# A change to a kernel

A Trainium2 kernel in Tile for eight cores. Each change is traced through the code before it is run; then its result is given, and at the end why.

## The inputs

From the reference program:

~~~python
kernel_name = 'mk_conv_preact_d4_conv_nhwc256_4b056c'
~~~

The reference program's inputs, by name, type and shape, before any split over the cores:

~~~text
x: bfloat16 [16, 64, 64, 256]
L0_conv_embeddings: bfloat16 [256, 1024]
L1_conv_Wf: bfloat16 [256, 32]
L1_conv_bf: bfloat16 [32]
L1_conv_Wg: bfloat16 [256, 32]
L1_conv_bg: bfloat16 [32]
L1_conv_Wh: bfloat16 [256, 256]
L1_conv_bh: bfloat16 [256]
L2_conv_w1: bfloat16 [256]
L2_conv_b1: bfloat16 [1]
L2_conv_w2: bfloat16 [256]
L2_conv_b2: bfloat16 [1]
L2_conv_w3: bfloat16 [256]
L2_conv_b3: bfloat16 [1]
L3_conv_w_qkv: bfloat16 [256, 384]
L3_conv_w_out: bfloat16 [128, 256]
L3_conv_b_out: bfloat16 [256]
L3_conv_gamma: bfloat16 [256]
L3_conv_beta: bfloat16 [256]
~~~

## The kernel

This version passes the check below.

~~~python
from concourse import bass, mybir
from concourse.libnrt import get_dma_mask_from_physical, logical_to_physical_core_id, PhysicalAddress, TRN2_NUM_CORES_PER_NODE
from concourse.masks import make_identity
F32 = mybir.dt.float32
BF = mybir.dt.bfloat16
U32 = mybir.dt.uint32
ALU = mybir.AluOpType
ACT = mybir.ActivationFunctionType
AX = mybir.AxisListType
NSM = 2
NG = 8
NT = 4
NK = NG * NT
T = 512
C = 256
KC = 1024
WARM = 48
GROUPS = [list(range(8))]
def input_shard_spec():
    return {"x": (("core_a", "core_b", "hbm"), None, None, None)}
def block_diagonal(nc, mask, size):
    nc.gpsimd.memset(mask, 0.0)
    pattern = [[-size, 128 // size], [0, size]]
    nc.gpsimd.affine_select(out=mask, in_=mask, compare_op=ALU.is_gt, fill=1.0, base=1 - size, pattern=pattern,
                            channel_multiplier=1)
    nc.gpsimd.affine_select(out=mask, in_=mask, compare_op=ALU.is_ge, fill=0.0, base=0, pattern=pattern,
                            channel_multiplier=1)
def kernel(tc, ins, outs):
    nc = tc.nc
    V, S, G, PE = nc.vector, nc.scalar, nc.gpsimd, nc.tensor
    out = outs[0]
    with (
        tc.sbuf_pool(name="const", bufs=1) as cp,
        tc.sbuf_pool(name="work", bufs=2) as wp,
        tc.psum_pool(name="pss", bufs=2) as pss,
        tc.psum_pool(name="psm", bufs=3) as psm,
        tc.psum_pool(name="psf", bufs=1) as psf,
        tc.tile_pool(name="dram", bufs=1, space=bass.MemoryType.DRAM) as dp,
        tc.manual_schedule(engines={mybir.EngineType.PE, mybir.EngineType.Activation, mybir.EngineType.DVE, mybir.EngineType.Pool}),
    ):
        def mm(shape, dt=F32):
            return psm.tile(shape, dt, name="mm", tag="mm")
        emb = cp.tile([128, 2, KC], BF, name="emb")
        xs = []
        for s in range(NSM):
            xs.append([cp.tile([128, NT, C], BF, name=f"x{s}_{g}") for g in range(NG)])
        def load(s, gs):
            xin = ins["x"][s].rearrange("a b c -> (a b) c").rearrange("(g t p) c -> g p t c", p=128, t=NT)
            for g in gs:
                nc.sync.dma_start(out=xs[s][g][:], in_=xin[g])
        nc.scalar.dma_start(out=emb[:], in_=ins["L0_conv_embeddings"].rearrange("(k p) n -> p k n", p=128))
        load(0, range(NG))
        onesb = cp.tile([128, 128], BF, name="onesb")
        V.memset(onesb[:], 1.0)
        halff = cp.tile([128, 128], F32, name="halff")
        V.memset(halff[:], -0.5)
        mhalf = cp.tile([128, 16], F32, name="mhalf")
        V.memset(mhalf[:], -0.5)
        ident = cp.tile([128, 128], BF, name="ident")
        make_identity(nc, ident[:])
        bd8 = cp.tile([128, 128], F32, name="bd8")
        block_diagonal(nc, bd8[:], 8)
        bgrp = cp.tile([128, 128], F32, name="bgrp")
        G.tensor_scalar(bgrp[:], bd8[:], 1.0 / (8 * 4096), None, ALU.mult)
        def copy(eng, o, i):
            if eng == "v":
                V.tensor_copy(o, i)
            else:
                S.copy(o, i)
        def new_sg():
            return wp.tile([128, NG, 4], F32, name="sg", bufs=3)
        def square(xt, eng, early=False):
            sq = wp.tile([128, NT, C], BF, name="e", bufs=3) if early else wp.tile([128, NT, C], BF, name="sq", bufs=2)
            if eng == "s":
                S.activation(sq[:], xt[:], ACT.Square)
            else:
                (V if eng == "v" else G).tensor_tensor(sq[:], xt[:], xt[:], ALU.mult)
            return sq
        def sums(sg, g, xt, sq, ceng="v"):
            st = mm([128, 2, 2, WARM])
            for k, src in enumerate((xt, sq)):
                for ch in range(2):
                    for t in range(NT):
                        PE.matmul(st[:, ch, k, :], src[:, t, ch * 128:(ch + 1) * 128], onesb[:, 0:WARM],
                                  start=t == 0, stop=t == NT - 1)
            copy(ceng, sg[:, g, :], st[:, :, :, 0:1].rearrange("p b c o -> p (b c o)"))
        nse = cp.tile([128, KC], F32, name="nse")
        tab = dp.tile([KC, C], BF, name="tab")
        def code_norms(h):
            esq = wp.tile([128, 2, 512], F32, name="sc", bufs=3)
            (G if h == 0 else V).tensor_tensor(esq[:], emb[:, :, h * 512:(h + 1) * 512], emb[:, :, h * 512:(h + 1) * 512], ALU.mult)
            yield
            V.tensor_tensor(esq[:, 0, :], esq[:, 0, :], esq[:, 1, :], ALU.add)
            yield
            ps = mm([128, 512])
            PE.matmul(ps[:], halff[:], esq[:, 0, :], start=True, stop=True)
            yield
            S.copy(nse[:, h * 512:(h + 1) * 512], ps[:])
            yield
        def code_table():
            tabs = wp.tile([128, 8, C], BF, name="sc", bufs=3)
            for kb in range(0, 8, 2):
                ps = mm([128, 2, C], BF)
                for k in range(2):
                    for ch in range(2):
                        PE.transpose(ps[:, k, ch * 128:(ch + 1) * 128], emb[:, ch, (kb + k) * 128:(kb + k + 1) * 128], ident[:])
                S.copy(tabs[:, kb:kb + 2, :], ps[:])
            nc.sync.dma_start(out=tab[:, :].rearrange("(k p) c -> p k c", p=128), in_=tabs[:])
        sg0 = new_sg()
        norms = [code_norms(h) for h in range(2)]
        next(norms[0])
        sq0 = {}
        for g in range(NG + 1):
            if g < NG:
                sq0[g] = square(xs[0][g], "vs"[g % 2])
            if g >= 1:
                sums(sg0, g - 1, xs[0][g - 1], sq0.pop(g - 1))
            if g in (3, 5, 6, 7):
                next(norms[0], None)
            if g in (2, 3, 6, 7):
                next(norms[1], None)
        wfg = cp.tile([128, 2, 64], BF, name="wfg")
        wh0 = wp.tile([128, NT, C], BF, name="h", bufs=3)
        w3 = cp.tile([128, 2, 3], BF, name="w3")
        wqkv = cp.tile([128, 2, 384], BF, name="wqkv")
        wout = cp.tile([128, C], BF, name="wout")
        bfg = cp.tile([64, 1], BF, name="bfg")
        bhb = cp.tile([128, C], BF, name="bhb")
        b3 = cp.tile([128, 3], BF, name="b3")
        gam = cp.tile([128, C], BF, name="gam")
        bet = cp.tile([128, C], BF, name="bet")
        brow0 = cp.tile([1, C], BF, name="brow0")
        wh = cp.tile([128, 2, C], BF, name="wh")
        bh = cp.tile([128, 2, C], F32, name="bh")
        b3f = cp.tile([128, 3], F32, name="b3f")
        bfgf = cp.tile([64, 1], F32, name="bfgf")
        wcat = cp.tile([128, 2 * C], BF, name="wcat")
        wmean = cp.tile([128, 1], F32, name="wmean")
        brow = cp.tile([1, 2 * C], BF, name="brow")
        btmp = cp.tile([1, C], F32, name="btmp")
        bmean = cp.tile([1, 1], F32, name="bmean")
        identf = cp.tile([128, 128], F32, name="identf")
        onesf = cp.tile([128, 128], F32, name="onesf")
        bd32 = cp.tile([128, 128], F32, name="bd32")
        attn = [cp.tile([128, NT, 128], BF, name=f"attn{i}") for i in range(2)]
        zcol = [cp.tile([128, NK, 128], BF, name=f"zcol{i}") for i in range(2)]
        vext = [cp.tile([128, NT, 130], BF, name=f"vext{i}") for i in range(2)]
        def load_weights():
            with nc.allow_non_contiguous_dma(reason="small weight vectors"):
                q = nc.sync
                q.dma_start(out=wfg[:, :, 0:32], in_=ins["L1_conv_Wf"].rearrange("(k p) n -> p k n", p=128))
                q.dma_start(out=wfg[:, :, 32:64], in_=ins["L1_conv_Wg"].rearrange("(k p) n -> p k n", p=128))
                q.dma_start(out=wh0[:, 0:2, :], in_=ins["L1_conv_Wh"].rearrange("(k p) n -> p k n", p=128))
                q.dma_start(out=wqkv[:], in_=ins["L3_conv_w_qkv"].rearrange("(k p) n -> p k n", p=128))
                q.dma_start(out=wout[:], in_=ins["L3_conv_w_out"][:, :])
                for i in range(3):
                    q.dma_start(out=w3[:, :, i:i + 1], in_=ins[f"L2_conv_w{i + 1}"].rearrange("(k p o) -> p k o", p=128, o=1))
                    q.dma_start(out=b3[:, i:i + 1], in_=ins[f"L2_conv_b{i + 1}"].rearrange("(o n) -> o n", o=1).to_broadcast([128, 1]))
                q.dma_start(out=bfg[0:32, :], in_=ins["L1_conv_bf"].rearrange("(n o) -> n o", o=1))
                q.dma_start(out=bfg[32:64, :], in_=ins["L1_conv_bg"].rearrange("(n o) -> n o", o=1))
                for t, n in ((bhb, "L1_conv_bh"), (gam, "L3_conv_gamma"), (bet, "L3_conv_beta")):
                    q.dma_start(out=t[:], in_=ins[n].rearrange("(o n) -> o n", o=1).to_broadcast([128, C]))
                q.dma_start(out=brow0[:], in_=ins["L3_conv_b_out"].rearrange("(o n) -> o n", o=1))
        def pool_consts():
            for a in zcol + attn:
                G.memset(a[:], 0.0)
            for a in vext:
                G.memset(a[:, :, 128:130], 1.0)
            make_identity(nc, identf[:])
            G.memset(onesf[:], 1.0)
            block_diagonal(nc, bd32[:], 32)
            G.tensor_scalar(bd32[:], bd32[:], 32.0 ** -0.5, None, ALU.mult)
        def weight_consts():
            G.tensor_scalar(wh[:], wh0[:, 0:2, :], 0.5, None, ALU.mult)
            for i in range(2):
                G.tensor_scalar(bh[:, i, :], bhb[:], 0.5, None, ALU.mult)
            G.tensor_copy(b3f[:], b3[:])
            G.tensor_copy(bfgf[:], bfg[:])
            yield
            wtmp = wp.tile([128, C], F32, name="th", bufs=2)
            V.tensor_reduce(wmean[:], wout[:], AX.X, ALU.add)
            V.tensor_scalar(wmean[:], wmean[:], -1.0 / C, None, ALU.mult)
            G.tensor_scalar(wtmp[:], wout[:], wmean[:], None, ALU.add)
            G.tensor_copy(wcat[:, 0:C], wtmp[:])
            G.tensor_tensor(wcat[:, C:], wtmp[:], gam[:], ALU.mult)
            yield
            V.tensor_reduce(bmean[:], brow0[:], AX.X, ALU.add)
            V.tensor_scalar(bmean[:], bmean[:], -1.0 / C, None, ALU.mult)
            G.tensor_scalar(btmp[:], brow0[:], bmean[:], 0.25, ALU.add, ALU.mult)
            G.tensor_copy(brow[:, 0:C], btmp[:])
            G.tensor_tensor(brow[:, C:], btmp[:], gam[0:1, :], ALU.mult)
            yield
        def stat(sg, g, xt, eng, lag, ceng="v", early=False):
            sq = square(xt, eng, early)
            for _ in range(lag):
                yield
            sums(sg, g, xt, sq, ceng)
            yield
        def stat_fin(d, key, sg):
            gp = mm([128, 4])
            sf = wp.tile([128, 4], F32, name="sf")
            V.tensor_reduce(sf[:], sg[:].rearrange("p g k -> p k g"), AX.X, ALU.add)
            PE.matmul(gp[:], bgrp[:], sf[:], start=True, stop=True)
            mv = wp.tile([128, 2, 2], F32, name="mv", bufs=4)
            V.tensor_copy(mv[:].rearrange("p a b -> p (a b)"), gp[:])
            rs = wp.tile([128, 2], F32, name="rs", bufs=4)
            nm = wp.tile([128, 2], F32, name="nm", bufs=4)
            V.tensor_tensor(rs[:], mv[:, :, 0], mv[:, :, 0], ALU.mult)
            V.tensor_tensor(rs[:], mv[:, :, 1], rs[:], ALU.subtract)
            V.tensor_scalar(rs[:], rs[:], 0.0, 1e-5, ALU.max, ALU.add)
            G.tensor_tensor(rs[:], rs[:], mhalf[:, 0:2], ALU.pow)
            yield
            V.scalar_tensor_tensor(nm[:], mv[:, :, 0], -1.0, rs[:], ALU.mult, ALU.mult)
            d[key] = (rs, nm)
            yield
        def normT(xt, rn, eng, hold=None, big=False):
            rs, nm = rn
            ps = pss.tile([128, 2, T], BF, name="sp", tag="sp") if big else mm([128, 2, T], BF)
            for ch in range(2):
                for t in range(NT):
                    PE.transpose(ps[:, ch, t * 128:(t + 1) * 128], xt[:, t, ch * 128:(ch + 1) * 128], ident[:])
            if hold:
                u = wp.tile([128, 2, T], BF, name="uh", bufs=19)
            else:
                u = wp.tile([128, 2, T], BF, name="uT", bufs=2)
            for ch in range(2):
                if eng[ch] == "v":
                    V.tensor_scalar(u[:, ch, :], ps[:, ch, :], rs[:, ch:ch + 1], nm[:, ch:ch + 1], ALU.mult, ALU.add)
                else:
                    S.activation(u[:, ch, :], ps[:, ch, :], ACT.Identity, bias=nm[:, ch:ch + 1], scale=rs[:, ch:ch + 1])
            return u
        def l0_index(d):
            if "pend" in d:
                xt, t, m, sc = d.pop("pend")
                ix = wp.tile([128, 8], U32, name="ix", bufs=4)
                V.max_index(ix[:], m[:, 1:2].to_broadcast([128, 8]), sc[:])
                G.indirect_dma_start(out=xt[:, t, :], out_offset=None, in_=tab[:, :],
                                     in_offset=bass.IndirectOffsetOnAxis(ap=ix[:, 0:1], axis=0), compute_op=ALU.add)
        def l0_chunk(d, xt, g, wide, sq_eng, u_eng):
            if g == 0:
                d["u0"] = normT(xt[0], d["rn0"], u_eng)
                yield
            u = d["u0"]
            for t in range(NT):
                sc = wp.tile([128, KC], F32, name="sc", bufs=3)
                m = wp.tile([128, 2], F32, name="m", bufs=4)
                big = pss.tile([128, 2, T], F32, name="sp", tag="sp") if wide else None
                for h in range(2):
                    ps = big[:, h, :] if wide else mm([128, 512])[:]
                    for ch in range(2):
                        PE.matmul(ps, u[:, ch, t * 128:(t + 1) * 128], emb[:, ch, h * 512:(h + 1) * 512],
                                  start=ch == 0, stop=ch == 1)
                    if not wide:
                        V.tensor_tensor_reduce(sc[:, h * 512:(h + 1) * 512], ps, nse[:, h * 512:(h + 1) * 512], 1.0,
                                               -3.0e38 if h == 0 else m[:, 0:1], ALU.add, ALU.max, accum_out=m[:, h:h + 1])
                    if h == 0:
                        if t == 1 and g < NG - 1:
                            d["u0"] = normT(xt[g + 1], d["rn0"], u_eng)
                        if t == 1 and g > 1:
                            sums(d["s1"], g - 2, xt[g - 2], d["sq1"][g - 2], "s" if wide else "v")
                    yield
                if wide:
                    V.tensor_tensor_reduce(sc[:], big[:].rearrange("p a b -> p (a b)"), nse[:], 1.0, -3.0e38,
                                           ALU.add, ALU.max, accum_out=m[:, 1:2])
                l0_index(d)
                d["pend"] = (xt[g], t, m, sc)
                if t == 2 and g > 0:
                    d["sq1"].append(square(xt[g - 1], sq_eng))
                yield
        def l0_end(d, xt, eng):
            g = NG - 1
            l0_index(d)
            yield
            yield
            yield
            sums(d["s1"], g - 1, xt[g - 1], d["sq1"][g - 1])
            sq = square(xt[g], eng)
            yield
            yield
            yield
            sums(d["s1"], g, xt[g], sq)
            yield
        def l1_chunk(d, xt, g, wide, u_eng, sq_eng):
            u = normT(xt[g], d["rn1"], u_eng, hold=wide)
            yield
            if not wide:
                yield
            fg = wp.tile([32, 2, T], BF, name="fg", bufs=2)
            ps = mm([64, T])
            for ch in range(2):
                PE.matmul(ps[:], wfg[:, ch, :], u[:, ch, :], start=ch == 0, stop=ch == 1)
            S.activation(fg[:, 0, :], ps[0:32, :], ACT.Identity, bias=bfgf[0:32, :])
            V.tensor_scalar(fg[:, 1, :], ps[32:64, :], bfgf[32:64, :], None, ALU.add)
            if not wide:
                yield
            h = wp.tile([128, NT, C], BF, name="h", bufs=3)
            big = pss.tile([128, NT, C], F32, name="sp", tag="sp") if wide else None
            for tp in range(2):
                ps = big[:, 2 * tp:2 * tp + 2, :] if wide else mm([128, 2, C])[:]
                for t in range(2):
                    for ch in range(2):
                        PE.matmul(ps[:, t, :], u[:, ch, (2 * tp + t) * 128:(2 * tp + t + 1) * 128], wh[:, ch, :],
                                  start=ch == 0, stop=ch == 1)
                if not wide:
                    V.tensor_tensor(h[:, 2 * tp:2 * tp + 2, :], ps, bh[:], ALU.add)
                    yield
            if wide:
                V.tensor_tensor(h[:], big[:], bh[:, 0:1, :].to_broadcast([128, NT, C]), ALU.add)
                yield
            sp = mm([128, NT, 64])
            for t in range(NT):
                for r in range(2):
                    o = t * 128 + r * 64
                    PE.matmul(sp[r * 64:(r + 1) * 64, t, :], fg[:, 1, o:o + 64], fg[:, 0, o:o + 64], start=True, stop=True)
            at = attn[g % 2]
            for r in range(2):
                sl = slice(r * 64, (r + 1) * 64)
                th = wp.tile([128, NT, 64], F32, name="th", bufs=2) if r == 0 else th
                S.activation(th[sl], sp[sl, :, :], ACT.Tanh, scale=0.5)
                G.tensor_scalar(at[sl, :, sl], th[sl], 1.0, None, ALU.add)
            yield
            if not wide:
                yield
            big = pss.tile([128, NT, C], F32, name="sp", tag="sp") if wide else None
            for tp in range(2):
                ps = big[:, 2 * tp:2 * tp + 2, :] if wide else mm([128, 2, C])[:]
                for k in range(2):
                    t = 2 * tp + k
                    PE.matmul(ps[:, k, :], at[:, t, :], h[:, t, :], start=True, stop=True)
                if not wide:
                    V.tensor_tensor(xt[g][:, 2 * tp:2 * tp + 2, :], ps, xt[g][:, 2 * tp:2 * tp + 2, :], ALU.add)
                    yield
            if wide:
                V.tensor_tensor(xt[g][:], big[:], xt[g][:], ALU.add)
                yield
            yield from stat(d["s2"], g, xt[g], sq_eng, 2 if wide else 4, early=wide)
        def pr_chunk(d, xt, g, u_eng):
            u = normT(xt[g], d["rn2"], u_eng, hold="u2")
            d["u2"].append(u)
            yield
            pp = mm([128, NT, 4])
            for t in range(NT):
                for ch in range(2):
                    PE.matmul(pp[:, t, 0:3], u[:, ch, t * 128:(t + 1) * 128], w3[:, ch, :], start=ch == 0, stop=ch == 1)
            V.tensor_tensor(d["av"][:, g * NT:(g + 1) * NT, :], pp[:, :, 0:3],
                            b3f[:].unsqueeze(1).to_broadcast([128, NT, 3]), ALU.add)
            yield
        def l2_prep(d, s):
            av = d["av"]
            gm = wp.tile([128, 2], F32, name="gm")
            V.tensor_reduce(gm[:, 0:1], av[:, :, 0], AX.X, ALU.max)
            V.tensor_reduce(gm[:, 1:2], av[:, :, 0], AX.X, ALU.min)
            V.tensor_scalar(gm[:, 1:2], gm[:, 1:2], -1.0, None, ALU.mult)
            ncl = zcol[0]
            V.memset(ncl[:, :, 6:9], 1.0)
            ra = wp.tile([128, NK, 1], F32, name="ra")
            a0 = av[:, :, 0:1]
            V.tensor_copy(ncl[:, :, 0:3], a0.to_broadcast([128, NK, 3]))
            V.tensor_tensor(ra[:], a0, ncl[:, :, 0:1], ALU.subtract)
            V.tensor_copy(ncl[:, :, 3:5], ra[:].to_broadcast([128, NK, 2]))
            V.tensor_tensor(ncl[:, :, 5:6], ra[:], ncl[:, :, 3:4], ALU.subtract)
            yield
            pt = mm([2, 128])
            PE.transpose(pt[:], gm[:], identf[:])
            g4 = wp.tile([2, 1], F32, name="g4")
            V.tensor_reduce(g4[:], pt[:], AX.X, ALU.max)
            d4 = wp.tile([2, 2], F32, name="d4")
            V.tensor_scalar(d4[:], identf[0:2, 0:2], g4[:], None, ALU.mult)
            nr = wp.tile([128, NK, 128], BF, name="nr")
            d["nr"] = nr
            for h in range(4):
                pn = mm([128, 8, 128], BF)
                for j in range(8):
                    PE.transpose(pn[:, j, :], ncl[:, 8 * h + j, :], ident[:])
                copy("sv"[h % 2], nr[:, 8 * h:8 * h + 8, :], pn[:])
                yield
            pb = mm([128, 2])
            PE.matmul(pb[:], onesf[0:2, :], d4[:], start=True, stop=True)
            ex = wp.tile([128, 2], F32, name="ex")
            V.tensor_copy(ex[:], pb[:])
            tcq = wp.tile([128, NK, 2], F32, name="tcq")
            V.tensor_copy(tcq[:, :, 0], av[:, :, 1])
            pm = wp.tile([128, NK], F32, name="pm")
            V.tensor_scalar(pm[:], av[:, :, 1], ex[:, 0:1], -1.0, ALU.mult, ALU.mult)
            V.scalar_tensor_tensor(tcq[:, :, 1], av[:, :, 1], ex[:, 1:2], pm[:], ALU.mult, ALU.min)
            mcl = zcol[1]
            mc6 = mcl[:, :, 0:12].rearrange("p n (k j) -> p n k j", j=6)
            rt = wp.tile([128, NK, 2], F32, name="rt")
            V.tensor_copy(mc6[:, :, :, 0], tcq[:])
            V.tensor_tensor(rt[:], tcq[:], mc6[:, :, :, 0], ALU.subtract)
            V.tensor_copy(mc6[:, :, :, 1], rt[:])
            V.tensor_tensor(mc6[:, :, :, 2], rt[:], mc6[:, :, :, 1], ALU.subtract)
            V.tensor_copy(mcl[:, :, 3:5], mcl[:, :, 0:2])
            V.tensor_copy(mcl[:, :, 5:6], mcl[:, :, 0:1])
            xcf = wp.tile([128, NK * 4 + WARM], BF, name="xc")
            xc = xcf[:, 0:NK * 4].rearrange("p (n k) -> p n k", k=4)
            V.memset(xcf[:, NK * 4:], 0.0)
            V.tensor_copy(xc[:, :, 0:1], av[:, :, 2:3])
            V.tensor_tensor(xc[:, :, 1:2], av[:, :, 2:3], xc[:, :, 0:1], ALU.subtract)
            V.memset(xc[:, :, 2:4], 1.0)
            d["xc"] = xcf
            yield
            d["mr"] = []
            for g in range(NG):
                pq = mm([128, T], BF)
                for t in range(NT):
                    PE.transpose(pq[:, t * 128:(t + 1) * 128], mcl[:, g * NT + t, :], ident[:])
                mr = wp.tile([128, T], BF, name="mr", bufs=11)
                copy("vs"[g % 2] if s == 0 else "v", mr[:], pq[:])
                d["mr"].append(mr)
                if g == 0 or s == 1:
                    yield
            yield
        def l2_sim(d, g, i):
            sp = pss.tile([128, 2, T], F32, name="sp", tag="sp")
            j, jj = divmod(i, 2)
            for k in range(2):
                q = 2 * jj + k
                PE.matmul(sp[:, k, :], d["nr"][:, NT * j + q, :], d["mr"][g][:], start=True, stop=True)
            return sp
        def l2_exp(sp):
            e = wp.tile([128, 2, T], BF, name="e", bufs=3)
            S.activation(e[:], sp[:], ACT.Exp)
            return e
        def l2_red(d, fp, e, i):
            j, jj = divmod(i, 2)
            for k in range(2):
                q = 2 * jj + k
                for mb in range(NT):
                    first = i == 0 and k == 0 and mb == 0
                    last = i == 15 and k == 1 and mb == NT - 1
                    PE.matmul(fp[:, mb, :], e[:, k, mb * 128:(mb + 1) * 128], d["xc"][:, 4 * (NT * j + q):4 * (NT * j + q) + WARM],
                              start=first, stop=last, skip_group_check=True)
        def l2_tail(d, xt, u, g, fs, sq_eng):
            nu = wp.tile([128, NT], F32, name="nu")
            V.tensor_tensor(nu[:], fs[:, :, 0], fs[:, :, 1], ALU.add)
            V.reciprocal(fs[:, :, 2], fs[:, :, 2])
            V.tensor_tensor(nu[:], nu[:], fs[:, :, 2], ALU.mult)
            yield
            gt = wp.tile([128, NT], F32, name="gt")
            S.activation(gt[:], nu[:], ACT.Tanh, scale=0.5)
            yield
            V.tensor_scalar(gt[:], gt[:], 0.5, 0.5, ALU.mult, ALU.add)
            for tp in range(2):
                ps = mm([128, 2, C])
                for k in range(2):
                    t = 2 * tp + k
                    for ch in range(2):
                        PE.matmul(ps[:, k, ch * 128:(ch + 1) * 128], u[:, ch, t * 128:(t + 1) * 128], ident[:],
                                  start=True, stop=True)
                for k in range(2):
                    t = 2 * tp + k
                    V.scalar_tensor_tensor(xt[:, t, :], ps[:, k, :], gt[:, t:t + 1], xt[:, t, :], ALU.mult, ALU.add)
                yield
            yield from stat(d["s3"], g, xt, sq_eng, 7 if sq_eng == "g" else 3)
        def xadd(xt, g):
            G.tensor_tensor(xt[g][:], xt[g][:], bet[:].unsqueeze(1).to_broadcast([128, NT, C]), ALU.add)
        def p1_chunk(d, xt, g, u_eng, wide):
            u = normT(xt[g], d["rn3"], u_eng, hold="u3", big=wide)
            d["u3"].append(u)
            if not wide or g < NG - 2:
                xadd(xt, g)
            yield
            kt = mm([128, T])
            for ch in range(2):
                PE.matmul(kt[:], wqkv[:, ch, 128:256], u[:, ch, :], start=ch == 0, stop=ch == 1)
            V.tensor_reduce(d["kmx"][:, g:g + 1], kt[:], AX.X, ALU.max)
            yield
        def kfin(d):
            km = wp.tile([128, 1], BF, name="km")
            V.tensor_reduce(km[:], d["kmx"][:], AX.X, ALU.max)
            kf = wp.tile([128, 1], F32, name="kf")
            V.tensor_copy(kf[:], km[:])
            nd = wp.tile([128, 128], BF, name="nd")
            V.tensor_scalar(nd[:], ident[:], kf[:], -1.0, ALU.mult, ALU.mult)
            d["nd"] = nd
            yield
        def p2_wide(d, xt, g):
            u, nd, acc = d["u3"][g], d["nd"], d["acc"]
            qk = pss.tile([128, 2, T], F32, name="sp", tag="sp")
            for t in range(NT):
                for ch in range(2):
                    PE.matmul(qk[:, 0, t * 128:(t + 1) * 128], u[:, ch, t * 128:(t + 1) * 128], wqkv[:, ch, 0:128], start=ch == 0, stop=ch == 1)
            for t in range(NT):
                for ch in range(2):
                    PE.matmul(qk[:, 1, t * 128:(t + 1) * 128], u[:, ch, t * 128:(t + 1) * 128], wqkv[:, ch, 128:256], start=ch == 0, stop=False)
                PE.matmul(qk[:, 1, t * 128:(t + 1) * 128], onesb[:], nd[:], start=False, stop=True)
            qp = qk[:, 0, :].rearrange("p (a b) -> p a b", b=32)
            qm = wp.tile([128, NT * 4, 1], F32, name="qm")
            V.tensor_reduce(qm[:, :, 0], qp, AX.X, ALU.max)
            qd = wp.tile([128, NT * 4, 32], F32, name="qd")
            V.tensor_tensor(qd[:], qp, qm[:].to_broadcast([128, NT * 4, 32]), ALU.subtract)
            yield
            vp = mm([128, NT, 128])
            for t in range(NT):
                for ch in range(2):
                    PE.matmul(vp[:, t, :], u[:, ch, t * 128:(t + 1) * 128], wqkv[:, ch, 256:384], start=ch == 0, stop=ch == 1)
            qe = wp.tile([128, NT * 4, 32], BF, name="qe")
            S.activation(qe[:], qd[:], ACT.Exp)
            ke = wp.tile([128, NT, 128], BF, name="ke")
            S.activation(ke[:].rearrange("p t k -> p (t k)"), qk[:, 1, :], ACT.Exp)
            ve = vext[g % 2]
            V.tensor_copy(ve[:, :, 0:128], vp[:])
            qs = wp.tile([128, NT * 4, 1], F32, name="qs")
            V.tensor_reduce(qs[:, :, 0], qe[:], AX.X, ALU.add)
            V.reciprocal(qs[:], qs[:])
            qn = wp.tile([128, NT * 4, 32], BF, name="qn")
            G.tensor_tensor(qn[:], qe[:], qs[:].to_broadcast([128, NT * 4, 32]), ALU.mult)
            yield
            for t in range(NT):
                PE.matmul(acc[:], ke[:, t, :], ve[:, t, 0:129], start=g == 0 and t == 0, stop=g == NG - 1 and t == NT - 1,
                          skip_group_check=True)
            pq = mm([128, T], BF)
            qf = qn[:].rearrange("p (t h) d -> p t (h d)", t=NT)
            for t in range(NT):
                PE.transpose(pq[:, t * 128:(t + 1) * 128], qf[:, t, :], ident[:])
            qt = wp.tile([128, T], BF, name="qt", bufs=NG)
            S.copy(qt[:], pq[:])
            d["qt"].append(qt)
            yield
        def p2_chunk(d, g):
            u, nd, acc = d["u3"][g], d["nd"], d["acc"]
            qp = mm([128, NT * 4, 32])
            for t in range(NT):
                for ch in range(2):
                    PE.matmul(qp[:, 4 * t:4 * t + 4, :], u[:, ch, t * 128:(t + 1) * 128], wqkv[:, ch, 0:128], start=ch == 0, stop=ch == 1)
            qm = wp.tile([128, NT * 4, 1], F32, name="qm")
            V.tensor_reduce(qm[:, :, 0], qp[:], AX.X, ALU.max)
            qd = wp.tile([128, NT * 4, 32], F32, name="qd")
            V.tensor_tensor(qd[:], qp[:], qm[:].to_broadcast([128, NT * 4, 32]), ALU.subtract)
            yield
            yield
            kp = mm([128, NT, 128])
            for t in range(NT):
                for ch in range(2):
                    PE.matmul(kp[:, t, :], u[:, ch, t * 128:(t + 1) * 128], wqkv[:, ch, 128:256], start=ch == 0, stop=False)
                PE.matmul(kp[:, t, :], onesb[:], nd[:], start=False, stop=True)
            qe = wp.tile([128, NT * 4, 32], BF, name="qe")
            S.activation(qe[:], qd[:], ACT.Exp)
            ke = wp.tile([128, NT, 128], BF, name="ke")
            S.activation(ke[:], kp[:], ACT.Exp)
            yield
            vp = mm([128, NT, 128])
            for t in range(NT):
                for ch in range(2):
                    PE.matmul(vp[:, t, :], u[:, ch, t * 128:(t + 1) * 128], wqkv[:, ch, 256:384], start=ch == 0, stop=ch == 1)
            ve = vext[g % 2]
            copy("v", ve[:, :, 0:128], vp[:])
            qs = wp.tile([128, NT * 4, 1], F32, name="qs")
            V.tensor_reduce(qs[:, :, 0], qe[:], AX.X, ALU.add)
            V.reciprocal(qs[:], qs[:])
            qn = wp.tile([128, NT * 4, 32], BF, name="qn")
            G.tensor_tensor(qn[:], qe[:], qs[:].to_broadcast([128, NT * 4, 32]), ALU.mult)
            yield
            yield
            cx = mm([128, 129])
            for t in range(NT):
                PE.matmul(cx[:], ke[:, t, :], ve[:, t, 0:129], start=t == 0, stop=t == NT - 1)
            if g == 0:
                V.tensor_copy(acc[:], cx[:])
            else:
                V.tensor_tensor(acc[:], cx[:], acc[:], ALU.add)
            yield
            pq = mm([128, T], BF)
            qf = qn[:].rearrange("p (t h) d -> p t (h d)", t=NT)
            for t in range(NT):
                PE.transpose(pq[:, t * 128:(t + 1) * 128], qf[:, t, :], ident[:])
            qt = wp.tile([128, T], BF, name="qt", bufs=NG)
            copy("v", qt[:], pq[:])
            d["qt"].append(qt)
            yield
        def l3_mat(d):
            acc = d["acc"]
            rk = wp.tile([128, 1], F32, name="rk")
            V.reciprocal(rk[:], acc[:, 128:129])
            cb = wp.tile([128, 128], BF, name="cb")
            V.scalar_tensor_tensor(cb[:], acc[:, 0:128], rk[:], bd32[:], ALU.mult, ALU.mult)
            yield
            pt = mm([128, 128], BF)
            PE.transpose(pt[:], cb[:], ident[:])
            ct = wp.tile([128, 128], BF, name="ct")
            V.tensor_copy(ct[:], pt[:])
            yield
            pm = mm([128, 2 * C])
            PE.matmul(pm[:], ct[:], wcat[:], start=True, stop=False)
            PE.matmul(pm[:], onesb[0:1, :], brow[:], start=False, stop=True)
            ms = wp.tile([128, 2 * C], BF, name="ms")
            V.tensor_copy(ms[:], pm[:])
            d["ms"] = ms
            yield
        def p3_var(d, g):
            qt, ms = d["qt"][g], d["ms"]
            mva = wp.tile([128, NT, 2], F32, name="mva", bufs=4)
            for tp in range(2):
                ps = mm([128, 2, C])
                for k in range(2):
                    t = 2 * tp + k
                    PE.matmul(ps[:, k, :], qt[:, t * 128:(t + 1) * 128], ms[:, 0:C], start=True, stop=True)
                for k in range(2):
                    t = 2 * tp + k
                    bs = wp.tile([128, 6], F32, name="bs", bufs=4)
                    V.bn_stats(bs[:], ps[:, k, :])
                    V.bn_aggr(mva[:, t, :], bs[:])
                yield
            rl = wp.tile([128, NT], F32, name="rl", bufs=NG + 1)
            V.tensor_scalar(rl[:], mva[:, :, 1], 1e-3, None, ALU.add)
            G.tensor_tensor(rl[:], rl[:], mhalf[:, 0:NT], ALU.pow)
            d["rl"].append(rl)
            yield
        def p3_out(d, xt, s, g):
            qt, ms, rl = d["qt"][g], d["ms"], d["rl"][g]
            for tp in range(2):
                ps = mm([128, 2, C])
                for k in range(2):
                    t = 2 * tp + k
                    PE.matmul(ps[:, k, :], qt[:, t * 128:(t + 1) * 128], ms[:, C:], start=True, stop=True)
                for k in range(2):
                    t = 2 * tp + k
                    V.scalar_tensor_tensor(xt[g][:, t, :], ps[:, k, :], rl[:, t:t + 1], xt[g][:, t, :], ALU.mult, ALU.add)
                yield
            yield
            send(s, g, xt[g][:].rearrange("p t c -> p (t c)"))
            yield
        def wide_var(d, g):
            qt, ms = d["qt"][g], d["ms"]
            big = pss.tile([128, NT, C], F32, name="sp", tag="sp")
            for t in range(NT):
                PE.matmul(big[:, t, :], qt[:, t * 128:(t + 1) * 128], ms[:, 0:C], start=True, stop=True)
            bs = [wp.tile([128, 6], F32, name="bs", bufs=4) for _ in range(NT)]
            for t in range(NT):
                V.bn_stats(bs[t][:], big[:, t, :])
            mva = wp.tile([128, NT, 2], F32, name="mva", bufs=4)
            for t in range(NT):
                V.bn_aggr(mva[:, t, :], bs[t][:])
            rl = wp.tile([128, NT], F32, name="rl", bufs=NG + 1)
            V.tensor_scalar(rl[:], mva[:, :, 1], 1e-3, None, ALU.add)
            G.tensor_tensor(rl[:], rl[:], mhalf[:, 0:NT], ALU.pow)
            d["rl"].append(rl)
        def wide_out(d, xt, s, g):
            qt, ms, rl = d["qt"][g], d["ms"], d["rl"][g]
            ps = [mm([128, 2, C]) for _ in range(2)]
            for t in range(NT):
                PE.matmul(ps[t // 2][:, t % 2, :], qt[:, t * 128:(t + 1) * 128], ms[:, C:], start=True, stop=True)
            y = [wp.tile([128, C], BF, name="y", bufs=3) for _ in range(2)]
            for t in range(2):
                S.activation(y[t][:], ps[0][:, t, :], ACT.Copy, scale=rl[:, t:t + 1])
            for t in range(2, NT):
                V.scalar_tensor_tensor(xt[g][:, t, :], ps[1][:, t - 2, :], rl[:, t:t + 1], xt[g][:, t, :], ALU.mult, ALU.add)
            for t in range(2):
                V.tensor_tensor(xt[g][:, t, :], y[t][:], xt[g][:, t, :], ALU.add)
            send(s, g, xt[g][:].rearrange("p t c -> p (t c)"))
        def send(s, g, ot):
            st = [wp.tile([128, NT * C], BF, name="uh", bufs=19) for _ in range(7)]
            with tc.collective(replica_groups=GROUPS, shared_outs=[t[:] for t in st], sems=1, stream="o", alternate_barrier_sems=True) as cc:
                (recv,) = cc.sems
                for arm in tc.SwitchCoreId([mybir.EngineType.Pool]):
                    r = arm.logical % 8
                    first = (arm.logical - r) % TRN2_NUM_CORES_PER_NODE
                    phys = [logical_to_physical_core_id(first + i, arm.node_id_4, trn_type="TRN2") for i in range(8)]
                    pa = PhysicalAddress.from_phys(phys[0])
                    if r != 0:
                        cc.remote_dma(st[r - 1][:], ot, remote_sem=recv, pid=pa.pnc, routing_id=arm.pa.rid,
                                      dma_engine_mask=get_dma_mask_from_physical(phys[r], phys[0]))
                    else:
                        inc = sum(bin(get_dma_mask_from_physical(p, phys[0])).count("1") for p in phys[1:])
                        cc.wait_entry_barrier(synchronizes=[t[:] for t in st])
                        cc.wait_inc(recv, inc, acquire=[t[:] for t in st])
            with tc.If(nc.sync.partition_id() == 0):
                for r in range(8):
                    dst = out[NSM * r + s].rearrange("a b c -> (a b) c").rearrange("(g t p) c -> g p t c", p=128, t=NT)[g]
                    src = ot if r == 0 else st[r - 1][:]
                    nc.sync.dma_start(out=dst, in_=src.rearrange("p (t c) -> p t c", c=C))
        def stagger(gens, lag):
            gens = list(gens)
            live, nxt, wait = [], 0, 0
            while live or nxt < len(gens):
                if nxt < len(gens) and wait <= 0:
                    live.append(gens[nxt])
                    nxt += 1
                    wait = lag
                wait -= 1
                for x in live[::-1]:
                    try:
                        next(x)
                    except StopIteration:
                        live.remove(x)
                yield
        def front0(s, d, fast):
            xt = xs[s]
            d["s1"], d["s2"] = new_sg(), new_sg()
            d["u2"], d["sq1"] = [], []
            d["av"] = wp.tile([128, NK, 3], F32, name="av")
            for g in range(NG):
                yield from l0_chunk(d, xt, g, fast, "g", "ss" if fast else "vv")
        def front1(s, d, fast):
            xt = xs[s]
            yield from l0_end(d, xt, "s" if fast else "g")
            yield from stat_fin(d, "rn1", d["s1"])
            yield from stagger([l1_chunk(d, xt, g, fast, "ss" if fast else "vv", "gs"[g % 2] if fast else "v") for g in range(NG)], 1 if fast else 5)
            yield from stat_fin(d, "rn2", d["s2"])
            yield from stagger([pr_chunk(d, xt, g, "ss" if fast else "vv") for g in range(NG)], 1)
            yield from l2_prep(d, s)
        def front(s, d, fast):
            yield from front0(s, d, fast)
            yield from front1(s, d, fast)
        def s0(s, d, eng):
            sg = new_sg()
            yield from stagger([stat(sg, g, xs[s][g], eng[g % len(eng)], 1) for g in range(NG)], 1)
            yield from stat_fin(d, "rn0", sg)
        def mid(s, d, sq_eng):
            d["s3"] = new_sg()
            sims, es, tails = {}, {}, []
            total = NG * 16
            fp = None
            for i in range(total + 2):
                if i == 0:
                    sims[0] = l2_sim(d, 0, 0)
                if i + 1 < total:
                    sims[i + 1] = l2_sim(d, *divmod(i + 1, 16))
                if i < total:
                    es[i] = l2_exp(sims.pop(i))
                k = i - 1
                if 0 <= k < total:
                    g, n = divmod(k, 16)
                    if n == 0:
                        fp = psf.tile([128, NT, WARM], F32, name="fp", tag="fp")
                    l2_red(d, fp, es.pop(k), n)
                    if n == 15:
                        fs = wp.tile([128, NT, 3], F32, name="fs")
                        V.tensor_copy(fs[:], fp[:, :, 0:3])
                        tails.append(l2_tail(d, xs[s][g], d["u2"][g], g, fs, sq_eng))
                for x in list(tails):
                    try:
                        next(x)
                    except StopIteration:
                        tails.remove(x)
                yield
            d["tails"] = tails
        def mid_end(d):
            tails = d["tails"]
            while tails:
                for x in list(tails):
                    try:
                        next(x)
                    except StopIteration:
                        tails.remove(x)
                yield
            yield from stat_fin(d, "rn3", d["s3"])
        def back(s, d, wide):
            xt = xs[s]
            d["u3"], d["qt"] = [], []
            d["kmx"] = wp.tile([128, NG], F32, name="kmx")
            d["acc"] = wp.tile([128, 129], F32, name="acc")
            yield from stagger([p1_chunk(d, xt, g, "ss" if wide and g % 2 else "vv", wide) for g in range(NG)], 1)
            yield from kfin(d)
            if wide:
                d["acc"] = psf.tile([128, 129], F32, name="fp", tag="fp")
                yield from stagger([p2_wide(d, xt, g) for g in range(NG)], 1)
                for g in range(NG - 2, NG):
                    xadd(xt, g)
            else:
                yield from stagger([p2_chunk(d, g) for g in range(NG)], 3)
            yield from l3_mat(d)
            d["rl"] = []
            if not wide:
                yield from stagger([p3_var(d, g) for g in range(NG)], 3)
        def last(s, d, wide):
            xt = xs[s]
            if not wide:
                yield from stagger([p3_out(d, xt, s, g) for g in range(NG)], 4)
                return
            wide_var(d, 0)
            for g in range(NG):
                if g + 1 < NG:
                    wide_var(d, g + 1)
                wide_out(d, xt, s, g)
                yield
        def run(gen):
            for _ in gen:
                pass
        def chain(*gens):
            for x in gens:
                yield from x
        def weave(main, *fills, drain=True):
            a, done, live = 0, [0] * len(fills), [True] * len(fills)
            for _ in main:
                a += 1
                for k, (fill, lo, hi, n) in enumerate(fills):
                    while live[k] and a > lo and done[k] * (hi - lo) < (a - lo) * n:
                        try:
                            next(fill)
                            done[k] += 1
                        except StopIteration:
                            live[k] = False
            print("WV", a, done, live)
            if drain:
                for fill, *_ in fills:
                    run(fill)
        da, db = {}, {}
        run(stat_fin(da, "rn0", sg0))
        code = front0(0, da, True)
        next(code)
        code_table()
        load_weights()
        load(1, range(NG))
        pool_consts()
        side = chain(weight_consts(), s0(1, db, "s"))
        for n, _ in enumerate(code):
            if n % 5 == 4:
                next(side, None)
        run(side)
        fb = front(1, db, False)
        weave(front1(0, da, True), (fb, 0, 46, 42), drain=False)
        import itertools
        fb, fb2 = itertools.tee(fb) if False else (fb, None)
        weave(mid(0, da, "g"), (fb, 0, 128, 112))
        weave(mid(1, db, "v"), (chain(mid_end(da), back(0, da, False)), 0, 78, 80), (last(0, da, False), 78, 132, 33))
        run(mid_end(db))
        run(back(1, db, True))
        run(last(1, db, True))
~~~

## The check

Each version is built for the chip and then run in the instruction-level simulator with its race detector on. The run must end, and the outputs must be finite and agree with the reference within bounds. A version can fail by a data race, a semaphore race, a deadlock, NaN or inf, wrong values, a read of memory that it has not written, or a refusal by the build. The simulator fills memory that was never written with NaN and refuses most reads of bytes that still belong to an earlier tile. Tile gives a tile its slot at its first write; tiles of one tag take their slots in the order in which the code first writes them, while other ready work may be reordered; a deadlock over slots is found when the kernel is built.

## Change 1, to the kernel above

~~~diff
--- before.py
+++ after.py
@@ -813,7 +813,7 @@
         weave(front1(0, da, True), (fb, 0, 46, 42), drain=False)
         import itertools
         fb, fb2 = itertools.tee(fb) if False else (fb, None)
-        weave(mid(0, da, "g"), (fb, 0, 128, 112))
+        weave(mid(0, da, "g"), (fb, 0, 128, 400))
         weave(mid(1, db, "v"), (chain(mid_end(da), back(0, da, False)), 0, 78, 80), (last(0, da, False), 78, 132, 33))
         run(mid_end(db))
         run(back(1, db, True))
~~~

### Trace

1. One hunk. In `weave(mid(0, da, "g"), (fb, 0, 128, 112))` the last number becomes 400. No instruction, shape or index changes. The emission order of `fb = front(1, db, False)` against `mid(0)` changes, so tags `mr` (bufs=11), `uh` (19), `mm` (3 PSUM), `nr`, `xc` (2) and `fp` (1) may see tiles of both samples in a new order. The four compute engines are under `tc.manual_schedule`, so each keeps code order.

2. Pace. The weave calls the fill while `done[k] * (hi - lo) < (a - lo) * n`. The m-th call therefore happens at the first a with (m-1)*128 < a*n. Before the change, a ends at 130 and 114 calls are made; the rest drain after `mid(0)`. With 400 there are about 3.1 calls per step.

3. How much of `fb` is already spent? The earlier weave's main is `front1(0, da, True)`: l0_end 7, stat_fin 2, l1 stagger 15, stat_fin 2, pr stagger 10, l2_prep 8, total 44. Calls made: ceil(44*42/46) = 41.

4. Where in `fb` are the `mr` tiles? front0 gives 1 + 8*12 = 97 yields; l0_end 7; stat_fin 2. The narrow l1 chunk has 14 yields, so with lag 5 the last starts at tick 36 and ends at tick 50, giving 50. Then stat_fin 2 and pr 10, total 168. l2_prep adds 1 + 4 + 1 before the `mr` loop. So mr[j] of sample 1 is emitted in call 175+j, which is m = 134+j.

5. Passing version: m = 134 is beyond 114, so all eight come in the drain, after the last `l2_sim` of sample 0. There every old `mr` has had its last reader emitted.

6. Changed version: mr[3] is m=137, a=44; mr[4] m=138, a=44; mr[5] m=139, mr[6] m=140 and mr[7] m=141 all at a=45. At a=45, i=44, and the newest sim emitted is 45, which belongs to g=2.

7. Slots for `mr`: sample 0 holds 8 of 11. Sample 1's mr[0..2] take the other three. mr[3] needs mr0[0], last read by sim 15; mr[4] needs mr0[1], sim 31. Both are already emitted. mr[5] needs mr0[2], last read by sim 47, emitted at i=46. mr[6] needs mr0[3], sim 63, at i=62. mr[7] needs mr0[4], sim 79.

8. Does mr[5] alone stop everything? Its copy is on VectorE (`"v"` for s=1), which waits. PE puts pq5, pq6, pq7 into the three `mm` slots and goes on to sims 46 and 47, since exp is on ScalarE. The g=1 tail's `sums` came at i=43, so neither i=45 nor i=46 needs `mm`. mr0[2] is released and mr[5] goes through.

9. Does mr[6] get through? VectorE waits on mr0[3], so on sim 63. At i=48, n=15 of g=2 emits `V.tensor_copy(fs[:], fp[:, :, 0:3])`, behind the blocked copy in VectorE's order; the Trainium skill's PSUM page states VectorE's queue is strict FIFO. At i=49 k=48 has n=0, so a new `fp` is taken from `psf`, bufs=1; its first matmul in `l2_red` waits for that fs copy. Matmuls keep program order (TensorE page), and sim 63 is emitted at i=62, behind this matmul. Cycle: mr[6] copy → sim 63 → red(48) → fs copy → mr[6] copy. No engine outside the loop can break it.

10. Remaining places. `uh`: 8 `u2` of sample 0 plus 8 of sample 1 is 16 of 19. `nr` and `xc` have two slots for two samples. `zcol` is read by sample 0's transposes before sample 1 rewrites it, with tracked dependencies. `av`, `gm` and similar come twice at bufs=2. None stops earlier.

11. Ranking: the slot cycle over `mr` and `fp` depends on fixed engine order alone, so it holds on every schedule, and slot cycles are found at build. No memory is misread, since the writer waits instead of overwriting. Forecast: deadlock.

Verdict before the run: it deadlocks (chance of passing: 3 in 100).

### Result

The version deadlocked.

~~~text
concourse.bass_interp.DeadlockException: Deadlock detected!
Tile mr_4516 (needed by I-4517, InstTensorCopy from kernel.py::67) is waiting for a slot of tag 'mr' (without tag= or offset=, a tile's tag is its name) of pool 'work' (bufs=11); all of that tag's slots are held by mr_2429, mr_2436, mr_2443, mr_2450, mr_2457, mr_4430, mr_4437, mr_4475, mr_4482, mr_4489, mr_4509.
Tile fp_4588 (needed by I-4589, InstMatmult from kernel.py::432) is waiting for a slot of tag 'fp' (without tag= or offset=, a tile's tag is its name) of pool 'psf' (bufs=1); all of that tag's slots are held by fp_3945.
If the tiles on a line above must be live at the same time, raise bufs= for their tag or give some of them another tag.
Core 0, ins I-4524, InstTensorCopy from kernel.py::67 deadlocked waiting for instruction I-4517, InstTensorCopy from kernel.py::67 to start in instruction I-4524
Core 0, ins I-4578, InstTensorCopy from kernel.py::730 deadlocked waiting for instruction I-4524, InstTensorCopy from kernel.py::67 to start in instruction I-4578
Core 0, ins I-4580, InstTensorTensor from kernel.py::436 deadlocked waiting for instruction I-4578, InstTensorCopy from kernel.py::730 to complete in instruction I-4580
Core 0, ins I-4581, InstReciprocal from kernel.py::437 deadlocked waiting for instruction I-4578, InstTensorCopy from kernel.py::730 to complete in instruction I-4581
Core 0, ins I-4581, InstReciprocal from kernel.py::437 deadlocked waiting for instruction I-4580, InstTensorTensor from kernel.py::436 to start in instruction I-4581
Core 0, ins I-4582, InstTensorTensor from kernel.py::438 deadlocked waiting for instruction I-4581, InstReciprocal from kernel.py::437 to complete in instruction I-4582
Core 0, ins I-4582, InstTensorTensor from kernel.py::438 deadlocked waiting for instruction I-4580, InstTensorTensor from kernel.py::436 to complete in instruction I-4582
[cut]
~~~

## Trying a fix

Step 9 found it: `mr_4516` waits while five sample-0 tiles remain among its eleven holders, and `fp_4588` waits on `fp_3945` through I-4578. A repair must emit each late `mr` after its predecessor's last sim; five more buffers would nearly exhaust SBUF.

~~~diff
--- before.py
+++ after.py
@@ -403,4 +403,6 @@
             d["mr"] = []
             for g in range(NG):
+                while s == 1 and da["at"] < 16 * (g - 2):
+                    yield
                 pq = mm([128, T], BF)
                 for t in range(NT):
@@ -714,4 +716,5 @@
             fp = None
             for i in range(total + 2):
+                d["at"] = i
                 if i == 0:
                     sims[0] = l2_sim(d, 0, 0)
~~~

At `at` = 16(g-2), sim 16(g-3)+15, the last reader of the old `mr[g-3]`, is already emitted, so every slot wait points backwards. The pace of 400 stays, and idle yields only use up calls. The largest gate is 96, below the final 129, so the drain ends. No memory is added. The remaining risk is the shared `sq` and `mm` order; at most two `sq` tiles are live and in this weave `mm` is never held over a yield. Chance of passing: 88 in 100.

The patched version passed the check.

The run confirms that the gate removes the deadlock at the kept rate; the patched version was not run on a chip. It cures the fault, giving up only the early emission of `mr[5]` to `mr[7]`. "The largest gate is 96" should read 80. "Must emit" is too strong: in the deadlocked version the write of `mr[5]` was emitted before sim 47, the last reader it waits for, and still got its slot. "Would nearly exhaust SBUF" should read exceed: the tiles already take about 207 KiB.

## Why change 1 failed

The deciding rule comes from code and message: under `tc.manual_schedule` each listed engine keeps code order, and a slot frees only after its tile's last access, here its last reader. A write may wait for a reader emitted later, but not if that reader itself queues behind the write. At 112, sample 1's `mr` tiles came in the drain, where every wait pointed backwards. That placement protected them; nothing in `l2_prep` did.

On a chip. The build stops while the instructions are being ordered, so no program exists and nothing reaches a chip.

The trace in hindsight. The forecast was right, and step 9 decided it. Steps 4, 6 and 7 hold on a recount: `mr[j]` falls at m=134+j, so two tiles come at a=43, three at a=44 and three at a=45.

The result settles the doubt of step 8: `mr_4509`, sample 1's `mr[5]`, is among the holders, so it did get its slot. Step 1 is wrong to list `fp`: in this weave only `mid(0)` writes it, so the new rate brings no tile of the other sample to that tag. The pass of the patched version supports step 10: with the `mr` order mended and the rate still 400, no second fault showed.

To carry over. When a weave rate changes, recompute at which main step the filler first writes each tile of a shared tag, and check that every reader that frees its slot is emitted before it, or cannot queue behind the blocked write, whether directly in engine order or through other waits, such as one for another tile's slot.
